# A change to a kernel

A Trainium2 kernel in raw Bass. Each change is traced through the code before it is run; then its result is given, and at the end why.

## The kernel

This version passes the check below. Parts that the changes do not touch are left out, as marked.

~~~python
from contextlib import ExitStack
import math
import numpy as np
import concourse.bass as bass
from concourse import mybir
F32 = mybir.dt.float32
BF16 = mybir.dt.bfloat16
ALU = mybir.AluOpType
ACT = mybir.ActivationFunctionType
X_AXIS = mybir.AxisListType.X
P = 128
T = 2048
NT = T // P
# ... lines 14 to 20 stand in the diff
ET = ED // P
NS = 16
# ... lines 23 to 27 left out
DH = 64
INNER = H * DH
WIN = 32
# ... lines 31 to 38 left out
XRING, PRING = 8, 4
# ... lines 40 to 42 left out
    def up(self):
        self.n += 1
        return 1
class Area:
    def __init__(self, tensor, at=0):
        self.tensor, self.at = tensor, at
    def take(self, *shape):
        n = math.prod(shape[1:])
        here = self.tensor[0:shape[0], self.at:self.at + n]
        self.at += n
        if len(shape) == 3:
            return here.rearrange("p (a b) -> p a b", a=shape[1])
        if len(shape) == 4:
            return here.rearrange("p (a b c) -> p a b c", a=shape[1], b=shape[2])
        return here
# ... lines 58 to 68 left out
def bcast(ap, at, n):
    shape = list(ap.shape)
    return ap.unsqueeze(at).broadcast_to(shape[:at] + [n] + shape[at:])
# ... lines 72 to 77 left out
NV = H0 * DV0
NX = NV + NE + H0
# ... lines 80 to 83 left out
def opening_sp(k):
    S, d, s = k.sy, k.d, k.sem
# ... lines 86 to 88 left out
        here = slice(NT // 2 * q, NT // 2 * (q + 1))
        S.dma_start(k.x0[:, here, :], d["x"].rearrange("(t p) d -> p t d", p=P)[:, here, :]).then_inc(s(f"x{q}"), 16)
    S.dma_start(k.ident[:], d["ident"]).then_inc(s("heads"), 16)
    S.dma_start(k.wqT[:], d["wqT"]).then_inc(s("heads"), 16)
    S.dma_start(k.wvg[:, 0:NV + NE], d["wvg"]).then_inc(s("wv"), 16)
    S.dma_start(k.bv[:], d["bv"].partition_broadcast(P)).then_inc(s("wv"), 16)
# ... lines 95 to 100 stand in the diff
    S.dma_start(k.alog[:], d["alog"].rearrange("(a p) n -> p a n", p=P)).then_inc(s("kept"), 16)
    S.dma_start(k.wout[:], d["wout"].rearrange("(a p) n -> p a n", p=P)).then_inc(s("kept"), 16)
    S.dma_start(k.cols[:], d["cols"]).then_inc(s("kept"), 16)
    load_branch(k)
def opening_pe(k):
    E, s, ps = k.te, k.sem, k.ps
# ... lines 107 to 111 left out
    E.wait_ge(s("heads"), 32)
# ... lines 113 to 119 left out
    for b, heads in zip(HEAD_BANK, THREES):
# ... lines 121 to 132 left out
    for b, tiles in zip(TILE_BANK, THREES):
# ... lines 134 to 136 left out
def opening_act(k):
    A, s, ps = k.ac, k.sem, k.ps
# ... lines 139 to 145 left out
    for b, heads in zip(HEAD_BANK, THREES):
        n, h = len(heads), heads[0]
        of = ps[:, b, 0:n * (P + 1)].rearrange("p (h d) -> p h d", h=n)
        A.wait_ge(s("opening_mm"), h // 3 + 1)
        A.activation(k.G[:, h:h + n, :], of[:, :, 0:P], ACT.Copy, scale=P ** -0.5)
        A.activation(k.wvg[:, NV + NE + h:NV + NE + h + n], of[:, :, P], ACT.Copy, scale=P ** -0.5).then_inc(s("G"), 1)
    A.wait_ge(s("opening_mm"), 7)
    A.activation(k.bias[:], ps[:, 4, 0:2 * H0], ACT.Copy, scale=P ** -0.5).then_inc(s("G"), 1)
    A.wait_ge(s("kept"), 48)
    A.activation(k.alog[:], k.alog[:], ACT.Exp).then_inc(s("a_exp"), 1)
    for b, tiles in zip(TILE_BANK, THREES):
        n, t = len(tiles), tiles[0]
        A.wait_ge(s("val"), t // 3 + 1)
        A.activation(k.raw[:, t:t + n, :], ps[:, b, 0:n * NX].rearrange("p (t d) -> p t d", t=n)[:, :, NV:NX], ACT.Copy).then_inc(s("raw"), 1)
def opening_pool(k):
# ... lines 161 to 170 stand in the diff
    G.tensor_scalar(k.alog[:], k.alog[:], -1.0, None, ALU.mult).then_inc(s("g"), k.g.up())
def opening_dve(k):
    V, s, ps = k.ve, k.sem, k.ps
# ... lines 174 to 184 left out
        ins = V.bn_aggr(mv[:, t, :], stats[:, t, :])
# ... lines 186 to 189 left out
    V.reciprocal(k.st[:, 1, :], k.st[:, 0, :]).then_inc(s("v"), k.v.up())
# ... lines 191 to 195 left out
    V.wait_ge(s("heads"), 32)
    V.tensor_copy(k.identb[:], k.ident[:])
    V.wait_ge(s("wv"), 48)
    V.tensor_copy(k.causal[:], k.causal32[:]).then_inc(s("mask"), 1)
    for b, tiles in zip(TILE_BANK, THREES):
# ... lines 201 to 207 stand in the diff
    V, s = k.ve, k.sem
    V.tensor_reduce(k.g1[:], k.raw[:, :, 0:NE], X_AXIS, ALU.max).then_inc(s("v"), k.v.up())
    V.wait_ge(s("v"), k.v.n)
    V.tensor_tensor(k.g2[:], k.raw[:, :, 0:NE], bcast(k.g1[:], 2, NE), ALU.subtract).then_inc(s("shifted"), 1)
def factor_dve(k):
    V, s = k.ve, k.sem
    V.wait_ge(s("raw"), 6)
    V.tensor_tensor(k.shift[:], k.raw[:, :, NE:NE + H0], bcast(k.bias[:, H0:2 * H0], 1, NT), ALU.add).then_inc(s("v"), k.v.up())
    V.wait_ge(s("v"), k.v.n)
    V.tensor_tensor(k.unit[:], k.shift[:], k.shift[:], ALU.subtract).then_inc(s("v"), k.v.up())
    V.wait_ge(s("v"), k.v.n)
    V.tensor_scalar(k.unit[:], k.unit[:], 1.0, None, ALU.add).then_inc(s("shift"), 1)
def gates_dve(k):
    V, s = k.ve, k.sem
    V.wait_ge(s("gate_exp"), 1)
    V.tensor_reduce(k.g1[:], k.g2[:], X_AXIS, ALU.add).then_inc(s("v"), k.v.up())
    V.wait_ge(s("v"), k.v.n)
    V.reciprocal(k.g1[:], k.g1[:]).then_inc(s("v"), k.v.up())
    yield
    V.wait_ge(s("v"), k.v.n)
    V.tensor_tensor(k.gate[:], k.g2[:], bcast(k.g1[:], 2, NE), ALU.mult).then_inc(s("v"), k.v.up())
# ... lines 229 to 235 stand in the diff
    yield
    V.wait_ge(s("v"), k.v.n)
    V.tensor_tensor(k.cmp2[:], k.cmp2[:], bcast(k.lower[:], 1, NT), ALU.mult).then_inc(s("v"), k.v.up())
# ... lines 239 to 243 left out
    V.tensor_reduce(k.g2[:], k.cmp1[:], X_AXIS, ALU.add).then_inc(s("v"), k.v.up())
# ... lines 245 to 251 left out
    V.tensor_reduce(k.g1[:], k.gate[:], X_AXIS, ALU.add).then_inc(s("v"), k.v.up())
# ... lines 253 to 256 left out
    V.reciprocal(k.g1[:], k.g1[:]).then_inc(s("v"), k.v.up())
    V.wait_ge(s("v"), k.v.n)
    V.tensor_tensor(k.gate[:], k.gate[:], bcast(k.g1[:], 2, NE), ALU.mult).then_inc(s("gate"), 1)
TH = T // 2
NTH = NT // 2
HALF = T // 2 // WIN
NB = 3 * H0
# ... lines 264 to 276 stand in the diff
PAD = KC - 1
class Events:
    def __init__(self, names):
        self.at = {name: i + 1 for i, name in enumerate(names)}
        self.n = 0
    def up(self, name):
# ... lines 283 to 289 stand in the diff
COMBINE = {70: (0, 6), 104: (6, 12)}
COMBINE_LAST = 12
# ... lines 292 to 300 left out
def is_square(b):
    return b >= H0 and BATCH[b][2] == 0
def piece(U):
    b, i = divmod(U, NTH)
    h, half, part = BATCH[b]
    return b, i, part * KB, KB if is_square(b) else (i + 1) * P
def group_of(b):
    h, half, part = BATCH[b]
    return H0 * half + h
def step_of(U):
    V = U - FIRST
    return V // 2 if V >= 0 and V % 2 == 0 else None
SLOTS = []
for U in range(NU):
    SLOTS.append(("piece", U, 0))
    if step_of(U) in VISITS:
        SLOTS.append(("visit", *VISITS[step_of(U)]))
SLOT_OF = {U: z for z, (what, U, i) in enumerate(SLOTS) if what == "piece"}
def beside(U):
# ... lines 320 to 323 left out
    if i < 2 and b + 1 < NB:
        return "queries", group_of(b) + 1, i
    if i >= 2 and tile is not None:
# ... lines 327 to 336 stand in the diff
def scanned_in(j):
    if j is None:
# ... lines 339 to 349 left out
    S, d, s = k.sy, k.d, k.sem
# ... lines 351 to 356 left out
    S, s = k.sy, k.sem
    at = u // NS * CH
# ... lines 359 to 362 left out
    A, s = k.ac, k.sem
# ... lines 364 to 366 left out
        ins = A.activation(k.dc[:, u % 2, a, :], k.dl(u // NS)[:, a, :], ACT.Exp, scale=k.alog[:, a, u % NS:u % NS + 1])
    ins.then_inc(s("decay"), 1)
def unit_inputs(k, u):
    G, s, b = k.gp, k.sem, u % 2
# ... lines 371 to 375 left out
    V, s = k.ve, k.sem
# ... lines 377 to 381 left out
        ins = V.tensor_tensor_scan(h, k.dc[:, b, a, :], h, k.last[:, i, a:a + 1] if c else 0.0, ALU.mult, ALU.add)
# ... lines 383 to 388 left out
def unit_outputs(k, u):
    G, s, b = k.gp, k.sem, u % 2
# ... lines 391 to 393 left out
    G.tensor_tensor(k.hx[:, b, :, :], k.hx[:, b, :, :], bcast(k.bc[:, 1, b, :], 1, ET), ALU.mult).then_inc(s("h_c"), 1)
# ... lines 395 to 397 left out
    S, s, b, t, r = k.sy, k.sem, n % 2, n % NT, n % XRING
    S.dma_start(k.xc[:, r, 0:DH], k.xs[:, t + 1, 0:DH]).then_inc(s(f"xc{b}"), 16)
    S.dma_start(k.xc[1:P, r, DH:P], k.xs[0:P - 1, t + 1, DH:P]).then_inc(s(f"xc{b}"), 16)
    S.dma_start(k.xc[0:1, r, DH:P], k.xs[P - 1:P, t, DH:P]).then_inc(s(f"xc{b}"), 16)
def attention_sp(k):
# ... lines 403 to 424 stand in the diff
    for U in range(NU):
# ... lines 426 to 435 stand in the diff
            fetch_tile(k, 0)
            fetch_tile(k, 1)
        elif j == 46:
            S.wait_ge(s("half_dve"), at["dve"]["conv1"])
            S.wait_ge(s("half_pool"), at["pool"]["tail"])
            S.dma_start(k.wqk[0], d["lwqk"][0, :, :]).then_inc(s("wqk0"), 16)
        elif j == 49:
            S.wait_ge(s("half_act"), at["act"]["xd0"])
            S.dma_start(k.bc_d[:, 0:TH], k.xd[R:RX, :]).then_inc(s("bc_saved"), 16)
# ... lines 445 to 449 left out
def attention_pe(k):
    E, s, ps = k.te, k.sem, k.ps
    gated = Count()
    at = {e: k.ev[e].at for e in k.ev}
    def pair_free(z):
        what, U, i = SLOTS[z]
# ... lines 456 to 458 left out
        E.wait_ge(s("prob"), U + 1)
        what, n, c = beside(U)
        if what == "queries":
            E.wait_ge(s("qp"), 2 * n + c + 1)
        elif what == "experts":
            E.wait_ge(s("xe"), 2 * n + c + 1)
    def queries(group, c, to):
        t0 = group // H0 * TH + c * 512
        E.matmul(to, k.G[:, group % H0, :], k.xnT[:, t0:t0 + 512], start=True, stop=True, skip_group_check=True).then_inc(s("qp_mm"), 1)
    def experts(t, half, to):
# ... lines 469 to 484 stand in the diff
            queries(n, c, ps[:, r + 1, :])
# ... lines 486 to 492 stand in the diff
                mm = E.transpose(to[:, t // 4, t % 4 * P:(t % 4 + 1) * P], k.sa[:, t, :, :].rearrange("p h v -> p (h v)"), k.ident[:])
        elif what == "out":
# ... lines 495 to 497 left out
        elif what == "hat":
            E.wait_ge(s("half_pool"), at["pool"]["hat"])
# ... lines 500 to 522 left out
    def issue(z):
        what, n, i = SLOTS[z]
        if what == "piece":
            scores(n, z)
# ... lines 527 to 579 stand in the diff
    at = {e: k.ev[e].at for e in k.ev}
    def queries(c):
# ... lines 582 to 590 stand in the diff
        V.wait_ge(s("prob"), U + 1)
        if i == 0 and b >= 2:
            V.wait_ge(s("value_mm"), b - 1)
        V.transpose(k.probT[x][:, i * STRIDE[x]:i * STRIDE[x] + nk], k.prob[:, U % 2, 0:nk]).then_inc(s("prob_turned"), 1)
    def moments(i, src):
# ... lines 596 to 598 left out
        ins.then_inc(s("half_dve"), ev.up(f"stats{i}"))
        V.wait_ge(s("half_dve"), ev.n)
# ... lines 601 to 604 left out
        V.tensor_scalar(k.st[:, 3, 0:NTH], mv[:, :, 1], EPS, None, ALU.add).then_inc(s("half_dve"), ev.up(f"var{i}"))
    def conv(a, t):
# ... lines 607 to 615 left out
            ins.then_inc(s("v"), k.v.up())
        else:
# ... lines 618 to 628 stand in the diff
        elif j == 15:
            V.wait_ge(s("half_pool"), at["pool"]["xn"])
            moments(2, k.xn[:, 0:NTH, :])
        elif j in TAP_ROWS:
# ... lines 633 to 643 left out
    for z, (what, U, i) in enumerate(SLOTS):
# ... lines 645 to 652 left out
            next(gates, None)
        if step_of(U) is not None:
# ... lines 655 to 673 stand in the diff
        A.activation(k.qp[:, group % 2, c * 512:(c + 1) * 512], of, ACT.Identity, bias=k.bias[:, h:h + 1]).then_inc(s("qp"), 1)
    def experts(t, half, of):
        A.wait_ge(s("expert_mm"), 2 * t + half + 1)
# ... lines 677 to 695 stand in the diff
            ins = A.activation(k.sqr.rearrange("p t d -> p (t d)"), banks, ACT.Copy)
        elif what == "mo":
            ins = A.activation(k.mo_out[:, 4 * i:4 * i + 4, :].rearrange("p t d -> p (t d)"), banks[:, 0:512], ACT.Copy)
# ... lines 699 to 710 left out
        to = k.work[:, a, :]
# ... lines 712 to 719 left out
        here = k.mneg[:, FIRST + 2 * NTH * h0:FIRST + 2 * NTH * h1]
# ... lines 721 to 738 left out
        for n, (J, heads) in enumerate(COMBINE.items()):
# ... lines 740 to 742 left out
    for z, (what, U, i) in enumerate(SLOTS):
        if what == "visit":
# ... lines 745 to 751 stand in the diff
        elif fill == "experts":
            experts(n, c, of)
        if U == 1:
# ... lines 755 to 764 stand in the diff
        elif U >= FIRST and scanned_in(step_of(U - 1) + 1) is not None:
# ... lines 766 to 773 stand in the diff
    at = {e: k.ev[e].at for e in k.ev}
    combined = Count()
    def values(b):
# ... lines 777 to 783 stand in the diff
            G.wait_ge(s("xe"), 2 * t + half + 1)
            G.wait_ge(s("gate"), 1)
            G.tensor_tensor(here, here, bcast(k.gate[:, t, 4 * half:4 * half + 4], 2, P), ALU.mult).then_inc(s("g"), k.g.up())
# ... lines 787 to 794 left out
        here = k.acc[:, 0:NTH, :] if what == "out" else k.acc[:, 4 * i:4 * i + 4, :]
# ... lines 796 to 804 left out
    def rate(a):
# ... lines 806 to 810 left out
        G.tensor_tensor(x, x, k.work[:, a, :], ALU.add).then_inc(s("half_pool"), ev.up(f"delta{a}"))
    def part_shares(h0, h1):
        e = k.mneg[:, FIRST:NU].rearrange("p (h w i) -> p h w i", w=2, i=NTH)[:, h0:h1]
        more = k.g2[:].rearrange("p t e -> p (t e)")[:, 0:NTH * (h1 - h0)].rearrange("p (h i) -> p h i", i=NTH)
        G.wait_ge(s("prob"), FIRST + 2 * NTH * h1)
        G.wait_ge(s("g"), k.g.n)
        G.tensor_tensor(more, e[:, :, 1, :], e[:, :, 0, :], ALU.subtract).then_inc(s("g"), k.g.up())
        G.wait_ge(s("g"), k.g.n)
# ... lines 819 to 836 stand in the diff
            normal(1, k.xn[:, 0:NTH, :], k.acc[:, 0:NTH, :], "xn")
        elif j == 16:
            normal(2, k.hat, k.xn[:, 0:NTH, :], "hat")
        elif j == 18:
            G.wait_ge(s("small"), 80)
            here = k.acc[:, 0:NTH, :]
            G.tensor_tensor(here, here, k.xn[:, 0:NTH, :], ALU.add).then_inc(s("half_pool"), ev.up("rest1"))
            G.wait_ge(s("half_pool"), ev.n)
            G.tensor_tensor(here, here, bcast(k.bout[:], 1, NTH), ALU.add).then_inc(s("half_pool"), ev.up("rest2"))
            G.memset(k.mxp[:, :, 0:PAD], 0.0).then_inc(s("half_pool"), ev.up("pad"))
        elif j == 24:
            G.wait_ge(s("half_pool"), at["pool"]["xn"])
# ... lines 849 to 853 left out
        elif j in (56, 57):
# ... lines 855 to 865 left out
        for n, (J, (h0, h1)) in enumerate(COMBINE.items()):
# ... lines 867 to 873 stand in the diff
            c = u // NS
# ... lines 875 to 877 left out
    for U in range(NU):
# ... lines 879 to 882 left out
        if j is not None:
# ... lines 884 to 888 left out
            if VISITS.get(j - 1, ("", 0))[0] == "mo":
                output(*VISITS[j - 1])
        if i == 5 and beside(U - 2)[0] == "experts":
# ... lines 892 to 899 stand in the diff
HAT_STEP, SILU_STEPS, FACTOR_STEP, RATE_STEPS = 2, {9: 0, 15: 1}, 16, {17: 0, 18: 1}
assert sum(TAPS.values()) == ET * KC
def conv_share(n):
    done = sum(TAPS[i] for i in TAPS if i < n)
    return [divmod(i, KC) for i in range(done, done + TAPS.get(n, 0))]
# ... lines 905 to 916 stand in the diff
    for q in range(2):
        V.wait_ge(s("out_mm"), q + 1)
        V.tensor_tensor(here[:, 4 * q:4 * q + 4, :], here[:, 4 * q:4 * q + 4, :], acc_from[:, q, :].rearrange("p (t d) -> p t d", d=P), ALU.add).then_inc(s("out_sum"), 1)
def centre_dve(k):
    V, s = k.ve, k.sem
    here, xn, st = k.acc[:, NTH:NT, :], k.xn[:, NTH:NT, :], k.st[:, :, 0:NTH]
    V.wait_ge(s("out_sum"), 2)
    V.tensor_reduce(st[:, 0, :], here, X_AXIS, ALU.add).then_inc(s("v"), k.v.up())
# ... lines 925 to 927 left out
    V.tensor_tensor(xn, here, bcast(st[:, 1, :], 2, P), ALU.add).then_inc(s("ln_centred"), 1)
def variance_dve(k):
    V, s, st = k.ve, k.sem, k.st[:, :, 0:NTH]
# ... lines 931 to 938 left out
def normal_dve(k):
    V, s = k.ve, k.sem
    xn, st = k.xn[:, NTH:NT, :], k.st[:, :, 0:NTH]
# ... lines 942 to 944 left out
    V.tensor_tensor(k.hat, xn, bcast(st[:, 2, :], 2, P), ALU.mult).then_inc(s("hat"), 1)
def conv_dve(k, a, t):
    V, s = k.ve, k.sem
# ... lines 948 to 951 left out
        ins = V.tensor_scalar(y, x[:, 0:TH], k.taps[:, a, 0:1], k.cols[:, 6 + a:7 + a], ALU.mult, ALU.add)
    else:
        V.wait_ge(s("v"), k.conv_at)
        ins = V.scalar_tensor_tensor(y, x[:, t:t + TH], k.taps[:, a, t:t + 1], y, ALU.mult, ALU.add)
# ... lines 956 to 993 left out
    what = (("up1", 8), ("up2", 9), ("turn_normal", 6), ("up0", 7))[n % 4]
# ... lines 995 to 1003 left out
    S, d, s, b = k.sy, k.d, k.sem, l % 2
# ... lines 1005 to 1012 left out
    S, d, s = k.sy, k.d, k.sem
# ... lines 1014 to 1056 left out
        at = slice((c - NCH // 2) * CH, (c - NCH // 2 + 1) * CH)
# ... lines 1058 to 1135 left out
def transformer_pe(k):
    E, s, ps = k.te, k.sem, k.ps
# ... lines 1138 to 1146 left out
        at = ("q", "k").index(what) * INNER
        to = pair((what, n), *until)
# ... lines 1149 to 1154 left out
        to = pair(("rows_" + what, n), *((what + "T", n + 1),) if what == "q" or (n + 1) % FRAME == 0 else (("halo", halos(n + 1)),))
# ... lines 1156 to 1167 left out
    def scores_first(n):
        to = pair(("scores", n), ("weighed", n + 1))
        for w in range(4):
            for o in range(2):
                here, of = slice(o * DH, (o + 1) * DH), o * DH + (WIN if w else 0)
                E.matmul(to[WIN * w:WIN * (w + 1), o, :], k.identb[here, of:of + WIN], k.band[here, 0 if n % NT == 0 else 1, :], start=True, stop=False,
                         skip_group_check=True)
# ... lines 1175 to 1183 left out
        to = pair((place, n), ("folded", 2 * l + half + 1))
# ... lines 1185 to 1190 left out
    def mix(n):
        to = [pair((f"mix{i}", n), ("mixT", 2 * n + i + 1)) for i in range(2)]
# ... lines 1193 to 1195 left out
        for half in range(2):
            for w in range(4):
                at = slice(WIN * w, WIN * (w + 1))
                of = k.xc[at, n % XRING, :] if half == 0 else k.xp[at, n % PRING, :]
# ... lines 1200 to 1202 left out
    def side(n):
# ... lines 1204 to 1212 left out
        to = pair(("side", n), *until)
# ... lines 1214 to 1219 left out
        if n in CHUNK_OUT:
            E.wait_ge(s("y_gated"), CHUNK_OUT[n] - NCH // 2 + 1)
            for t in range(2):
                for a in range(ET):
                    mm = E.matmul(to[:, 0, (1 + t) * P:(2 + t) * P], k.yg[:, a, t * P:(t + 1) * P], k.wout[:, a, :], start=a == 0, stop=a == ET - 1,
                                  skip_group_check=True)
# ... lines 1226 to 1238 left out
    def up(m, j, to):
        o, w = FCH[j]
        E.wait_ge(s("xfT"), m + 1)
        l = m // (NT // 4)
        E.wait_ge(s(f"wf{l % 2}"), 96 * (l // 2 + 1))
        E.matmul(to[0:w, 0, :], k.w1[:, l % 2, FI + o:FI + o + w], k.xfT[:], start=True, stop=True)
        E.matmul(to[0:w, 1, :], k.w1[:, l % 2, o:o + w], k.xfT[:], start=True, stop=True).then_inc(s("up_mm"), 1)
    def down(m, to):
        E.wait_ge(s("hv"), 3 * m + 3)
        for t in range(4):
            for j, w in enumerate(FROWS):
                mm = E.matmul(to[:, 0, t * P:(t + 1) * P], k.hv[0:w, j, t * P:(t + 1) * P], k.w2[0:w, m // (NT // 4) % 2, j, :], start=j == 0, stop=j == 2,
                              skip_group_check=True)
        mm.then_inc(s("down_mm"), 1)
    def down_last(j):
        w = FROWS[j]
        to = pair(("down_last", 0)) if j == 0 else ps[:, 2 * k.pair["down_last", 0]:2 * k.pair["down_last", 0] + 2, :]
        E.wait_ge(s("hv"), 3 * LAST_FOUR + j + 1)
        for t in range(4):
            mm = E.matmul(to[:, 0, t * P:(t + 1) * P], k.hv[0:w, j, t * P:(t + 1) * P], k.w2[0:w, (L - 1) % 2, j, :], start=j == 0 and t == 0, stop=j == 2,
                          skip_group_check=True)
# ... lines 1260 to 1262 left out
        what, m = forward_step(n)
# ... lines 1264 to 1285 left out
        to = pair(("turn_sa", 0), ("turned_out", TURNED + 2))
# ... lines 1287 to 1292 left out
        to = pair(("out", 0), ("out_sum", 2))
# ... lines 1294 to 1300 left out
        to = pair(("extra", HAT_STEP), ("turned_out", TURNED + 4))
# ... lines 1302 to 1307 left out
        to = pair((place, n), ("in_out", 2 * IN_ORDER.index(m) + 2))
# ... lines 1309 to 1312 left out
        to = pair(("late", n), ("xd_out", 2))
# ... lines 1314 to 1319 left out
        to = pair(("late", n), ("dt_out", a + 1))
# ... lines 1321 to 1355 left out
        for place, l, half in FOLDS.get(n, ()):
# ... lines 1357 to 1368 left out
def transformer_act(k):
    A, s, ps = k.ac, k.sem, k.ps
# ... lines 1371 to 1399 left out
        to = k.wvo[:, l % 2, :, :].rearrange("p (o j) n -> p o j n", o=2)[:, :, 4 * half:4 * half + 4, :]
# ... lines 1401 to 1406 left out
    def keys_out(n):
        b = n % 2
        of = flat("rows_k", n).rearrange("p (j n) -> p j n", n=P)
# ... lines 1410 to 1418 left out
    def probs(n, o):
        of = pair("scores", n)[:, o, :]
# ... lines 1421 to 1456 left out
    def projected_in(place, n, m):
        for q in range(2):
            of = pair(place, n)[:, q, :]
# ... lines 1460 to 1479 left out
        to = k.dec[:, 0:TH]
        A.activation(to, k.delta[:, a, :], ACT.Abs).then_inc(s("dt_abs"), 1)
        A.wait_ge(s("dt_abs"), a + 1)
        A.activation(to, to, ACT.Exp, scale=-1.0).then_inc(s("a"), k.a.up())
        A.wait_ge(s("a"), k.a.n)
        A.activation(to, to, ACT.Ln, bias=1.0).then_inc(s("log1p"), 1)
# ... lines 1486 to 1530 left out
        for place, l, half in FOLDS.get(n, ()):
            folded(place, n, l, half)
        what, m = forward_step(n)
# ... lines 1534 to 1552 left out
def transformer_dve(k):
    V, s, ps = k.ve, k.sem, k.ps
# ... lines 1555 to 1557 left out
    def heads(*key):
        return pair(*key).rearrange("p a (h d) -> p (a h) d", d=DH)
    def top(n):
# ... lines 1561 to 1617 left out
        here = k.accf[:, 4 * q:4 * q + 4, :]
# ... lines 1619 to 1622 left out
        here = k.accf[:, NT - 4:NT, :]
# ... lines 1624 to 1627 left out
        here = k.accf[:, NT - 4:NT, :]
# ... lines 1629 to 1685 left out
        what, m = forward_step(n)
# ... lines 1687 to 1705 left out
def transformer_pool(k):
    G, s = k.gp, k.sem
# ... lines 1708 to 1737 left out
    def normal(what, n):
        w = 0 if what == "q" else 1
        of = k.rot[:, n % 2, w, 0, :].rearrange("p (h d) -> p h d", d=DH)
# ... lines 1741 to 1761 left out
        here = k.acc[:, NTH:NT, :]
# ... lines 1763 to 1788 left out
    for n in range(LAST_STEP):
# ... lines 1790 to 1810 left out
        if n in (3, 4):
# ... lines 1812 to 1814 left out
            rest = k.g.n
# ... lines 1816 to 1824 left out
    S, s = k.sy, k.sem
# ... lines 1826 to 1829 left out
def build(nc, d, out):
    k = Kernel(nc, d, out)
    with ExitStack() as ctx:
        def sb(name, shape, dt=F32, c=ctx):
            return c.enter_context(nc.sbuf_tensor(name, shape, dt))
        k.ps = ctx.enter_context(nc.psum_tensor("ps", [P, 8, 512], F32))
        k.ident, k.identb = sb("ident", [P, P]), sb("identb", [P, P], BF16)
        k.acc, k.ys, k.xs, k.st = sb("acc", [P, NT, P]), sb("ys", [P, NT + 1, P]), sb("xs", [P, NT + 2, P]), sb("st", [P, 4, NT])
        k.xn = k.ys[:, 1:NT + 1, :]
        k.x0 = k.xs[:, 1:NT + 1, :]
        k.last, k.tail, k.half = sb("last", [P, NS, ET]), sb("tail", [P, ET, PAD]), sb("half", [P, 1])
# ... lines 1841 to 1844 left out
        area, k.xc = sb("area", [P, AREA]), sb("xc", [P, XRING, P])
        branch_weights(k, sb)
        wqk0 = sb("wqk0", [P, ET * (PAD + TH)])
# ... lines 1848 to 1863 stand in the diff
            k.sa, k.saT = k.work[:, 0, :].rearrange("p (g h v) -> p g h v", g=NTH, h=H0), k.work[:, 1, :]
            k.cmp1, k.cmp2 = (k.work[:, i, :].rearrange("p (t a b) -> p t a b", t=NT, a=NE) for i in range(2))
            k.raw = k.work[:, 0, 0:NT * (NE + H0)].rearrange("p (t i) -> p t i", t=NT)
            k.wqT, k.wkT, k.G = (sb(n, [P, H0, w], c=c) for n, w in (("wqT", P), ("wkT", P + 1), ("G", P)))
            k.bqk, k.bias, k.bprod, k.ones0 = sb("bqk", [P, H0, 2], c=c), sb("bias", [P, 2 * H0], c=c), sb("bprod", [P, H0], c=c), sb("ones0", [P, P], c=c)
            k.shift = k.unit = sb("shift", [P, NT, H0], c=c)
            k.causal, k.causal32 = sb("causal", [P, P], BF16, c=c), sb("causal32", [P, P], c=c)
            k.we, k.lower = sb("we", [P, NE * P], c=c), sb("lower", [P, NE, NE], c=c)
# ... lines 1872 to 1880 stand in the diff
            k.mxp = wqk0[:].rearrange("p (a t) -> p a t", a=ET)
            k.hat, k.mxT = k.y0[:, 0, :].rearrange("p (t d) -> p t d", d=P), k.y0[:, 1, :]
# ... lines 1883 to 1940 left out
def constants():
# ... lines 1942 to 1945 left out
    half = np.arange(0, DH, 2, dtype=np.float64)
# ... lines 1947 to 1949 left out
    scale = base[None, :] ** (pos / (WIN // 2))
# ... lines 1951 to 1956 left out
    turn = np.zeros((2 * DH, 2 * DH))
    fac = base ** (FRAME * P / (WIN // 2))
    for h in range(2):
        for f in range(DH):
# ... lines 1961 to 1967 stand in the diff
    rows = [np.where(keep & ((j >= WIN) | (q % DH >= WIN)), 0.0, -1e30), np.where(keep, 0.0, -1e30)]
    c["band"] = np.stack([np.tile(x, (1, 8)) for x in rows], 1).astype(np.float32)
# ... lines 1970 to 2008 left out
~~~

## The check

Each version is built for the chip and then run in the instruction-level simulator with its race detector on. The run must end, and the outputs must be finite and agree with the reference within bounds. A version can fail by a data race, a semaphore race, a deadlock, NaN or inf, wrong values, a read of memory that it has not written, or a refusal by the build. The simulator fills memory that was never written with NaN and refuses most reads of bytes that still belong to an earlier tile.

## Change 1, to the kernel above

~~~diff
--- before.py
+++ after.py
@@ -14,7 +14,6 @@
 EPS = 1e-5
 H0 = 16
 DV0 = 8
-VW = DV0 + 1
 KB = 1024
 NE = 8
 ED = 256
@@ -95,6 +94,7 @@
     S.dma_start(k.causal32[:], d["causal"]).then_inc(s("wv"), 16)
     S.dma_start(k.lower[:], d["lower"].partition_broadcast(P)).then_inc(s("rest"), 16)
     S.dma_start(k.pick[:], d["pick"]).then_inc(s("rest"), 16)
+    S.dma_start(k.own[:], d["own"]).then_inc(s("rest"), 16)
     S.dma_start(k.bp[:], d["bp"].partition_broadcast(P)).then_inc(s("rest"), 16)
     S.dma_start(k.we[:].rearrange("p (e m) -> p e m", e=NE), d["we"].rearrange("e d m -> d e m")).then_inc(s("rest"), 16)
     S.dma_start(k.wp, d["wp"]).then_inc(s("rest"), 16)
@@ -161,10 +161,8 @@
     G, s = k.gp, k.sem
     G.memset(k.xs[:, 0, :], 0.0)
     G.memset(k.xs[:, NT + 1, :], 0.0)
-    G.memset(k.valL[:, :, :, DV0], 1.0)
-    G.memset(k.vb[:], 0.0).then_inc(s("g"), k.g.up())
     G.wait_ge(s("ln_part"), NT // 4)
-    G.wait_ge(s("rest"), 80)
+    G.wait_ge(s("rest"), 96)
     G.tensor_tensor(k.x0, k.x0, bcast(k.bp[:], 1, NT), ALU.add).then_inc(s("g"), k.g.up())
     G.memset(k.half[:], -0.5)
     G.wait_ge(s("a_exp"), 1)
@@ -201,7 +199,7 @@
         n, t = len(tiles), tiles[0]
         V.wait_ge(s("opening_mm"), 8 + t // 3)
         for i in tiles:
-            ins = V.tensor_tensor(k.valL[:, i, :, 0:DV0], ps[:, b, (i - t) * NX:(i - t) * NX + NV].rearrange("p (h v) -> p h v", h=H0),
+            ins = V.tensor_tensor(k.valL[:, :, i, :], ps[:, b, (i - t) * NX:(i - t) * NX + NV].rearrange("p (h v) -> p h v", h=H0),
                                   k.bv[:].rearrange("p (h v) -> p h v", h=H0), ALU.add)
         ins.then_inc(s("val"), 1)
 def logits_dve(k):
@@ -229,7 +227,7 @@
     yield
     mine, other = bcast(k.gate[:], 3, NE), bcast(k.gate[:], 2, NE)
     V.wait_ge(s("v"), k.v.n)
-    V.wait_ge(s("rest"), 80)
+    V.wait_ge(s("rest"), 96)
     V.tensor_tensor(k.cmp1[:], other, mine, ALU.is_gt)
     yield
     V.tensor_tensor(k.cmp2[:], other, mine, ALU.is_equal).then_inc(s("v"), k.v.up())
@@ -264,13 +262,8 @@
 BATCH = [(h, 0, 0) for h in range(H0)] + [(h, 1, part) for h in range(H0) for part in range(2)]
 NU = NTH * NB
 FIRST = NTH * H0
-TURNS = [list(range(b, min(b + 3, H0))) for b in range(0, H0, 3)] + [list(range(b, min(b + 3, NB))) for b in range(H0, NB, 3)]
-LAST_OF = {turn[-1]: n for n, turn in enumerate(TURNS)}
-TURN_OF = {b: n for n, turn in enumerate(TURNS) for b in turn}
-PLACE = {b: j for turn in TURNS for j, b in enumerate(turn)}
-FIRST_TURNS = TURN_OF[H0 - 1] + 1
-VB = 2 * VW + WIN
 STRIDE = (KB, KB - P)
+PAIRS = 3
 CH = 256
 NCH = T // CH
 UNITS = NCH * NS
@@ -283,7 +276,7 @@
         self.n += 1
         assert self.at[name] == self.n, name
         return 1
-VISITS = {7: ("sa", 0), 9: ("out", 0), 17: ("hat", 0), 19: ("in", 0), 21: ("in", 1), 23: ("in", 2), 25: ("in", 3), 47: ("xd", 0), 50: ("dt", 0), 52: ("dt", 1),
+VISITS = {8: ("sa", 0), 10: ("out", 0), 17: ("hat", 0), 19: ("in", 0), 21: ("in", 1), 23: ("in", 2), 25: ("in", 3), 47: ("xd", 0), 50: ("dt", 0), 52: ("dt", 1),
           98: ("mo", 0), 127: ("mo", 1)}
 FIRST_SCAN = 61
 TAP_ROWS = range(22, 45)
@@ -327,10 +320,10 @@
         return "experts", tile, i - 2
     return None, 0, 0
 def shares(b):
-    return (5, 5, 5, 5, 6, 6) if is_square(b) else (2, 4, 5, 6, 7, 8)
+    return (4, 4, 4, 5, 5, 5, 5) if is_square(b) else (2, 3, 4, 5, 5, 6, 7)
 def value_steps(U):
     b, i = divmod(U, NTH)
-    if b == 0 or not 1 <= i <= 6:
+    if b == 0 or i == 0:
         return range(0)
     n = shares(b)
     return range(sum(n[:i - 1]), sum(n[:i]))
@@ -403,22 +396,20 @@
     S, d, s = k.sy, k.d, k.sem
     at = {e: k.ev[e].at for e in k.ev}
     def save_values(heads, half):
+        S.wait_ge(s("val"), 6 if half else 3)
         tiles = slice(NTH * half, NTH * (half + 1))
-        S.wait_ge(s("val"), 6 if half else 3)
-        for h in heads:
-            S.dma_start(k.v_d[h, half].rearrange("c a n -> (c a) n"), k.valL[:, tiles, h, :]).then_inc(s("vd"), 16)
+        S.dma_start(k.v_d[heads, half].rearrange("h c a n -> (c a) h n"), k.valL[:, heads, tiles, :].rearrange("p h t v -> p h (t v)")).then_inc(s("vd"), 16)
     def stage_values(b):
         h, half, part = BATCH[b]
         if b >= 2:
             S.wait_ge(s("vb"), b - 1)
         for c in range(4):
             S.dma_start(k.staged[WIN * c:WIN * (c + 1), b % 2, :, :], k.v_d[h, part].rearrange("c a n -> a c n")).then_inc(s(f"staged{b % 2}"), 16)
-    S.wait_ge(s("g"), 1)
-    save_values(range(2), 0)
-    S.wait_ge(s("vd"), 32)
+    save_values(slice(0, 2), 0)
+    S.wait_ge(s("vd"), 16)
     stage_values(0)
     stage_values(1)
-    save_values(range(2, H0), 0)
+    save_values(slice(2, H0), 0)
     S.dma_start(k.rotary[:], d["rotary"]).then_inc(s("qks"), 16)
     S.dma_start(k.qks[:].rearrange("p a b -> p (a b)"), d["qks"][0].partition_broadcast(P)).then_inc(s("qks"), 16)
     S.dma_start(k.turn[:], d["turn"]).then_inc(s("fixed"), 16)
@@ -426,10 +417,10 @@
         b, i, j = *divmod(U, NTH), step_of(U)
         if i == 2 and b + 2 < NB:
             if b == 0:
-                S.wait_ge(s("vd"), 16 * H0)
-                save_values(range(H0), 1)
+                S.wait_ge(s("vd"), 32)
+                save_values(slice(0, H0), 1)
             elif b == H0 - 1:
-                S.wait_ge(s("vd"), 32 * H0)
+                S.wait_ge(s("vd"), 48)
             stage_values(b + 2)
         if j == 26:
             S.wait_ge(s("half_pool"), at["pool"]["first"])
@@ -469,16 +460,16 @@
         E.matmul(to, k.xnT[:, t * P:(t + 1) * P], k.we[:, half * 512:(half + 1) * 512], start=True, stop=True, skip_group_check=True).then_inc(s("expert_mm"), 1)
     def scores(U, z):
         b, i, k0, nk = piece(U)
-        group, r = group_of(b), 2 * (z % 2)
+        group, r = group_of(b), 2 * (z % PAIRS)
         E.wait_ge(s("qp"), 2 * group + i // 4 + 1)
-        diag = not is_square(b)
+        masked = (nk - P) // 512 if BATCH[b][2] else None
+        if masked is not None:
+            o = (nk - P) % 512
+            E.matmul(ps[:, r + masked, o:o + P], k.identb[:], k.causal[:], start=True, stop=False, skip_group_check=True)
         for o in range(0, nk, 512):
             w = min(512, nk - o)
             mm = E.matmul(ps[:, r + o // 512, 0:w], k.qp[:, group % 2, i * P:(i + 1) * P], k.xnT[:, k0 + o:k0 + o + w],
-                          start=True, stop=not (o + w == nk and diag), skip_group_check=True)
-        if diag:
-            j, o = (nk - P) // 512, (nk - P) % 512
-            mm = E.matmul(ps[:, r + j, o:o + P], k.identb[:], k.causal[:], start=False, stop=True, skip_group_check=True)
+                          start=o // 512 != masked, stop=True, skip_group_check=True)
         mm.then_inc(s("score"), 1)
         what, n, c = beside(U)
         if what == "queries":
@@ -486,7 +477,7 @@
         elif what == "experts":
             experts(n, c, ps[:, r + 1, :])
     def visit(what, i, z):
-        to = ps[:, 2 * (z % 2):2 * (z % 2) + 2, :]
+        to = ps[:, 2 * (z % PAIRS):2 * (z % PAIRS) + 2, :]
         if what == "sa":
             E.wait_ge(s("half_dve"), at["dve"]["sa"])
             for t in range(NTH):
@@ -527,53 +518,55 @@
         else:
             visit(n, i, z)
     def values(b, steps):
-        x, j, turn = b % 2, PLACE[b], TURN_OF[b]
+        x = b % 2
         if not steps:
             return
         if steps[0] == 0:
             E.wait_ge(s("vb"), b + 1)
             E.wait_ge(s("prob_turned"), NTH * (b + 1))
-            if j == 0 and turn:
-                E.wait_ge(s("oL"), turn)
+            if b >= 2:
+                E.wait_ge(s("oL"), b - 1)
         for f in steps:
             c, i0 = f % 4, 0 if is_square(b) else f // 4
-            for q in range(4):
-                at = slice(WIN * q, WIN * (q + 1))
-                if i0 == NTH - 1:
-                    o = i0 * STRIDE[x] + WIN * f
-                    of = k.probT[x][at, o:o + WIN]
-                else:
-                    of = k.probT[x][at, 0:NTH * STRIDE[x]].rearrange("p (i n) -> p i n", i=NTH)[:, i0:NTH, WIN * f:WIN * (f + 1)]
-                mm = E.matmul(ps[WIN * c:WIN * (c + 1), 4 + q, WIN * i0:WIN * NTH], k.vb[at, x, NTH * c + f // 4, VB - WIN - VW * j:VB - VW * j], of,
-                              start=j == 0 and f < 4, stop=b in LAST_OF and f >= HALF - 4, skip_group_check=True)
+            if i0 == NTH - 1:
+                o = i0 * STRIDE[x] + WIN * f
+                of = k.probT[x][:, o:o + WIN]
+            else:
+                of = k.probT[x][:, 0:NTH * STRIDE[x]].rearrange("p (i n) -> p i n", i=NTH)[:, i0:NTH, WIN * f:WIN * (f + 1)]
+            mm = E.matmul(ps[WIN * c:WIN * (c + 1), 6 + x, WIN * i0:WIN * NTH], k.vb[:, x, NTH * c + f // 4, :], of, start=f < 4, stop=f >= HALF - 4,
+                          skip_group_check=True)
         if steps[-1] == HALF - 1:
             mm.then_inc(s("value_mm"), 1)
-    def gather(turn):
-        E.wait_ge(s("ot"), turn + 1)
+    def gather(b):
+        E.wait_ge(s("ot"), b + 1)
         for i in range(NTH):
-            mm = E.matmul(ps[:, 4, 256 + 3 * VW * i:256 + 3 * VW * (i + 1)], k.oT[:, i, :, :].rearrange("p q n -> p (q n)"), k.pick[:], start=True, stop=True,
-                          skip_group_check=True)
+            for q in range(4):
+                mm = E.matmul(ps[WIN * q:WIN * (q + 1), 6 + b % 2, 256 + DV0 * i:256 + DV0 * (i + 1)], k.oT[:, b % 2, WIN * i:WIN * (i + 1)],
+                              k.pick[:, DV0 * q:DV0 * (q + 1)], start=True, stop=True, skip_group_check=True)
         mm.then_inc(s("pick_mm"), 1)
     queries(0, 0, ps[:, 5, :])
     E.wait_ge(s("G"), 7)
     queries(0, 1, ps[:, 4, :])
     E.wait_ge(s("mask"), 1)
     E.wait_ge(s("raw"), 2)
-    E.wait_ge(s("rest"), 80)
+    E.wait_ge(s("rest"), 96)
     issue(0)
     E.wait_ge(s("raw"), 4)
     issue(1)
     E.wait_ge(s("raw"), 6)
+    E.wait_ge(s("qp"), 2)
+    issue(2)
     for z, (what, U, i) in enumerate(SLOTS):
         if what == "piece" and U >= NTH:
             values(U // NTH - 1, value_steps(U))
-        if z + 2 < len(SLOTS):
+        if z + PAIRS < len(SLOTS):
             pair_free(z)
-            issue(z + 2)
-        if what == "piece" and U % NTH == NTH - 1 and U // NTH - 1 in LAST_OF:
-            gather(LAST_OF[U // NTH - 1])
+            issue(z + PAIRS)
+        if what == "piece" and U % NTH == 1 and U // NTH >= 2:
+            gather(U // NTH - 2)
+    gather(NB - 2)
     values(NB - 1, range(HALF))
-    gather(len(TURNS) - 1)
+    gather(NB - 1)
 def attention_dve(k):
     V, s, ps = k.ve, k.sem, k.ps
     ev = k.ev["dve"]
@@ -582,9 +575,13 @@
         V.wait_ge(s("qp_mm"), c + 1)
         V.tensor_scalar(k.qp[:, 0, c * 512:(c + 1) * 512], ps[:, 5 - c, :], k.bias[:, 0:1], None, ALU.add).then_inc(s("qp"), 1)
     def top(U, z):
-        nk, r = piece(U)[3], 2 * (z % 2)
+        nk, r = piece(U)[3], 2 * (z % PAIRS)
+        of = ps[:, r:r + 2, :].rearrange("p a b -> p (a b)")[:, 0:nk]
         V.wait_ge(s("score"), U + 1)
-        V.tensor_reduce(k.mneg[:, U:U + 1], ps[:, r:r + 2, :].rearrange("p a b -> p (a b)")[:, 0:nk], X_AXIS, ALU.max, negate=True).then_inc(s("top"), 1)
+        if U < FIRST:
+            V.tensor_tensor(of[:, nk - P:nk], of[:, nk - P:nk], k.causal32[:], ALU.add).then_inc(s("v"), k.v.up())
+            V.wait_ge(s("v"), k.v.n)
+        V.tensor_reduce(k.mneg[:, U:U + 1], of, X_AXIS, ALU.max, negate=True).then_inc(s("top"), 1)
     def turn_probs(U):
         b, i, k0, nk = piece(U)
         x = b % 2
@@ -618,11 +615,11 @@
             ins.then_inc(s("half_dve"), ev.up(f"conv{a}"))
     def branch(j):
         if j == 5:
-            V.wait_ge(s("oL"), FIRST_TURNS)
-            V.reciprocal(k.rec0, k.oL1[:, :, :, DV0]).then_inc(s("half_dve"), ev.up("rec"))
-        elif j == 6:
+            V.reciprocal(k.rec0, k.dsum[:, 0:FIRST].rearrange("p (h i) -> p h i", i=NTH)).then_inc(s("half_dve"), ev.up("rec"))
+        elif j == 7:
             V.wait_ge(s("half_dve"), at["dve"]["rec"])
-            V.tensor_tensor(k.sa.rearrange("p g h v -> p h g v"), k.oL1[:, :, :, 0:DV0], bcast(k.rec0, 3, DV0), ALU.mult).then_inc(s("half_dve"), ev.up("sa"))
+            V.wait_ge(s("oL"), H0)
+            V.tensor_tensor(k.sa.rearrange("p g h v -> p h g v"), k.oL1, bcast(k.rec0, 3, DV0), ALU.mult).then_inc(s("half_dve"), ev.up("sa"))
         elif j == 12:
             V.wait_ge(s("half_pool"), at["pool"]["acc0"])
             moments(1, k.acc[:, 0:NTH, :])
@@ -655,19 +652,21 @@
             branch(step_of(U))
         elif U >= FIRST and scanned_in(step_of(U - 1)) is not None:
             unit_scan(k, scanned_in(step_of(U - 1)))
+    V.wait_ge(s("combined"), 2 * len(COMBINE) + 4)
+    V.reciprocal(k.rec0, k.dsum[:, FIRST:NU].rearrange("p (h w i) -> p h w i", w=2, i=NTH)[:, :, 0, :]).then_inc(s("v"), k.v.up())
 def attention_act(k):
     A, s, ps = k.ac, k.sem, k.ps
     ev = k.ev["act"]
     at = {e: k.ev[e].at for e in k.ev}
     def exp(U, z):
         b, i, k0, nk = piece(U)
-        r, (h, half, part) = 2 * (z % 2), BATCH[b]
+        r, (h, half, part) = 2 * (z % PAIRS), BATCH[b]
         g = NTH * half + i
         A.wait_ge(s("top"), U + 1)
         if U >= 2:
             A.wait_ge(s("prob_turned"), U - 1)
         A.activation(k.prob[:, U % 2, 0:nk], ps[:, r:r + 2, :].rearrange("p a b -> p (a b)")[:, 0:nk], ACT.Exp,
-                     bias=k.mneg[:, U:U + 1], scale=k.unit[:, g, h:h + 1]).then_inc(s("prob"), 1)
+                     bias=k.mneg[:, U:U + 1], scale=k.unit[:, g, h:h + 1], accum_out=k.dsum[:, U:U + 1]).then_inc(s("prob"), 1)
     def queries(group, c, of):
         A.wait_ge(s("qp_mm"), 2 * group + c + 1)
         h = group % H0
@@ -677,19 +676,18 @@
         if t:
             A.wait_ge(s("acc"), t)
         A.activation(k.xe[:, 4 * half:4 * half + 4, :].rearrange("p e m -> p (e m)"), of, ACT.Copy).then_inc(s("xe"), 1)
-    def values_out(turn):
-        A.wait_ge(s("value_mm"), TURNS[turn][-1] + 1)
-        if turn:
-            A.wait_ge(s("pick_mm"), turn)
-        A.activation(k.oT.rearrange("p i q n -> p q i n"), ps[:, 4:8, 0:WIN * NTH].rearrange("p q (i n) -> p q i n", n=WIN), ACT.Copy).then_inc(s("ot"), 1)
-    def gathered(turn):
-        n, first = len(TURNS[turn]), TURNS[turn][0]
-        to = k.oL1[:, first:first + n] if first < H0 else k.oL2[:, first - H0:first - H0 + n]
-        A.wait_ge(s("pick_mm"), turn + 1)
-        A.activation(to.rearrange("p j i v -> p i j v"), ps[:, 4, 256:256 + 3 * VW * NTH].rearrange("p (i j v) -> p i j v", i=NTH, v=VW)[:, :, 0:n, :], ACT.Copy).then_inc(s("oL"), 1)
+    def values_out(b):
+        A.wait_ge(s("value_mm"), b + 1)
+        if b >= 2:
+            A.wait_ge(s("pick_mm"), b - 1)
+        A.activation(k.oT[:, b % 2, :], ps[:, 6 + b % 2, 0:WIN * NTH], ACT.Copy).then_inc(s("ot"), 1)
+    def gathered(b):
+        to = k.oL1[:, b] if b < H0 else k.oL2[:, b - H0]
+        A.wait_ge(s("pick_mm"), b + 1)
+        A.activation(to.rearrange("p i v -> p (i v)"), ps[:, 6 + b % 2, 256:256 + DV0 * NTH], ACT.Copy).then_inc(s("oL"), 1)
     def visit(what, i, z):
         A.wait_ge(s("half_pe"), at["pe"][f"{what}{i}"])
-        banks = ps[:, 2 * (z % 2):2 * (z % 2) + 2, :].rearrange("p a b -> p (a b)")
+        banks = ps[:, 2 * (z % PAIRS):2 * (z % PAIRS) + 2, :].rearrange("p a b -> p (a b)")
         if what == "sa":
             ins = A.activation(k.saT, banks, ACT.Copy)
         elif what == "out":
@@ -745,7 +743,7 @@
             visit(U, i, z)
             continue
         exp(U, z)
-        of = ps[:, 2 * (z % 2) + 1, :]
+        of = ps[:, 2 * (z % PAIRS) + 1, :]
         fill, n, c = beside(U)
         if fill == "queries":
             queries(n, c, of)
@@ -755,10 +753,10 @@
             A.wait_ge(s("shifted"), 1)
             A.activation(k.g2[:], k.g2[:], ACT.Exp).then_inc(s("gate_exp"), 1)
         b, i = divmod(U, NTH)
-        if i == NTH - 1 and b - 1 in LAST_OF:
-            values_out(LAST_OF[b - 1])
-        elif i == 0 and b - 2 in LAST_OF:
-            gathered(LAST_OF[b - 2])
+        if i == 0 and b >= 2:
+            values_out(b - 2)
+        elif i == 2 and b >= 2:
+            gathered(b - 2)
         j = step_of(U)
         if j is not None:
             branch(j)
@@ -766,8 +764,10 @@
             A.wait_ge(s("half_pool"), at["pool"]["du"])
             unit_decay(k, scanned_in(step_of(U - 1) + 1))
     weights(len(COMBINE) + 1, COMBINE_LAST, H0)
-    values_out(len(TURNS) - 1)
-    gathered(len(TURNS) - 1)
+    values_out(NB - 2)
+    gathered(NB - 2)
+    values_out(NB - 1)
+    gathered(NB - 1)
 def attention_pool(k):
     G, s = k.gp, k.sem
     ev = k.ev["pool"]
@@ -777,7 +777,8 @@
         G.wait_ge(s(f"staged{b % 2}"), 64 * (b // 2 + 1))
         if b >= 2:
             G.wait_ge(s("value_mm"), b - 1)
-        G.tensor_copy(k.vb[:, b % 2, :, 2 * VW:3 * VW], k.staged[:, b % 2, :, :].rearrange("p c (t v) -> p (c t) v", v=VW)).then_inc(s("vb"), 1)
+        G.tensor_tensor(k.vb[:, b % 2, :, :].rearrange("p f (q v) -> p f q v", q=4), bcast(k.staged[:, b % 2, :, :].rearrange("p c (t v) -> p (c t) v", v=DV0), 2, 4),
+                        bcast(bcast(k.own[:], 1, HALF), 3, DV0), ALU.mult).then_inc(s("vb"), 1)
     def expert(t):
         for half in range(2):
             here = k.xe[:, 4 * half:4 * half + 4, :]
@@ -819,18 +820,21 @@
         G.tensor_scalar(e[:, :, 0, :], more, 0.0, None, ALU.min)
         ins = G.tensor_scalar(e[:, :, 1, :], more, -1.0, 0.0, ALU.mult, ALU.min)
         ins.then_inc(s("shares"), 1)
-    def combine(n, h0, h1, turns):
-        w = k.mneg[:, FIRST + 2 * NTH * h0:FIRST + 2 * NTH * h1]
+    def combine(n, h0, h1, done):
+        here = slice(FIRST + 2 * NTH * h0, FIRST + 2 * NTH * h1)
+        w, total = k.mneg[:, here], k.dsum[:, here]
         o = k.oL2[:, 2 * h0:2 * h1]
         both = o.rearrange("p b i v -> p (b i) v")
-        parts = o.rearrange("p (h w) i v -> p h w (i v)", w=2)
+        parts, totals = o.rearrange("p (h w) i v -> p h w (i v)", w=2), total.rearrange("p (h w i) -> p h w i", w=2, i=NTH)
         G.wait_ge(s("weights"), n)
-        G.wait_ge(s("oL"), turns)
-        G.tensor_tensor(both, both, bcast(w, 2, VW), ALU.mult).then_inc(s("combined"), combined.up())
+        G.tensor_tensor(total, total, w, ALU.mult)
+        G.wait_ge(s("oL"), done)
+        G.tensor_tensor(both, both, bcast(w, 2, DV0), ALU.mult).then_inc(s("combined"), combined.up())
         G.wait_ge(s("combined"), combined.n)
+        G.tensor_tensor(totals[:, :, 0, :], totals[:, :, 0, :], totals[:, :, 1, :], ALU.add)
         G.tensor_tensor(parts[:, :, 0, :], parts[:, :, 0, :], parts[:, :, 1, :], ALU.add).then_inc(s("combined"), combined.up())
     def branch(j):
-        if j == 10:
+        if j == 11:
             G.wait_ge(s("acc"), NTH)
             output("out", 0)
         elif j == 13:
@@ -867,7 +871,7 @@
             if j == J:
                 part_shares(h0, h1)
             elif j == J + 2:
-                combine(n + 1, h0, h1, TURN_OF[H0 + 2 * h1 - 1] + 1)
+                combine(n + 1, h0, h1, H0 + 2 * h1)
     def outputs(u):
         unit_outputs(k, u)
         if u % NS == NS - 1:
@@ -892,8 +896,8 @@
             expert(beside(U - 2)[1])
     part_shares(COMBINE_LAST, H0)
     output("mo", 1)
-    combine(len(COMBINE) + 1, COMBINE_LAST, H0 - 1, TURN_OF[NB - 3] + 1)
-    combine(len(COMBINE) + 1, H0 - 1, H0, len(TURNS))
+    combine(len(COMBINE) + 1, COMBINE_LAST, H0 - 1, NB - 2)
+    combine(len(COMBINE) + 1, H0 - 1, H0, NB)
 TURNED = NT // 4
 TAPS = {4: 3, 5: 3, 6: 3, 7: 3, 8: 3, 9: 3, 10: 2, 11: 3, 12: 3, 13: 2, 14: 2}
 IN_EXTRA, IN_LATE, IN_ORDER = {3: 2, 4: 3}, {3: 0, 4: 1}, (0, 2, 1, 3)
@@ -905,12 +909,9 @@
 def heads_dve(k):
     V, s = k.ve, k.sem
     o = k.oL2.rearrange("p (h w) i v -> p h w i v", w=2)
-    V.wait_ge(s("combined"), 2 * len(COMBINE) + 4)
-    V.reciprocal(k.rec0, o[:, :, 0, :, DV0]).then_inc(s("v"), k.v.up())
-    V.wait_ge(s("v"), k.v.n)
     for q in range(2):
         to = slice(4 * q, 4 * q + 4)
-        V.tensor_tensor(k.sa[:, to, :, :].rearrange("p g h v -> p h g v"), o[:, :, 0, to, 0:DV0], bcast(k.rec0[:, :, to], 3, DV0), ALU.mult).then_inc(s("sa"), 1)
+        V.tensor_tensor(k.sa[:, to, :, :].rearrange("p g h v -> p h g v"), o[:, :, 0, to, :], bcast(k.rec0[:, :, to], 3, DV0), ALU.mult).then_inc(s("sa"), 1)
 def residual_dve(k, acc_from):
     V, s, here = k.ve, k.sem, k.acc[:, NTH:NT, :]
     V.wait_ge(s("acc"), NT)
@@ -1848,16 +1849,16 @@
         k.wqk = [wqk0[:, 0:2 * INNER]]
         k.rotary, k.qks, k.turn = sb("rotary", [P, FRAME, 4, DH]), sb("qks", [P, 4, DH]), sb("turn", [P, P])
         k.wp, k.rec0 = sb("wp", [P, P])[:], sb("rec0", [P, H0, NTH])[:]
-        k.v_d = nc.dram_tensor("values_scratch", [H0, 2, 4, WIN, NTH * VW], F32).ap()
+        k.v_d = nc.dram_tensor("values_scratch", [H0, 2, 4, WIN, NTH * DV0], F32).ap()
         with ExitStack() as c:
             k.xnT = sb("xnT", [P, T], c=c)
             k.wvg, k.bv, k.bp = (sb(n, [P, w], c=c) for n, w in (("wvg", NX), ("bv", P), ("bp", P)))
             here = Area(area)
-            k.valL = here.take(P, NT, H0, VW)
-            k.oL1 = here.take(P, H0, NTH, VW)
+            k.valL = here.take(P, H0, NT, DV0)
+            k.oL1 = here.take(P, H0, NTH, DV0)
             here = Area(area)
             k.y0, k.delta = here.take(P, ET, TH), here.take(P, ET, TH)
-            k.oL2, k.work = here.take(P, 2 * H0, NTH, VW), here.take(P, ET, TH)
+            k.oL2, k.work = here.take(P, 2 * H0, NTH, DV0), here.take(P, ET, TH)
             k.probT = [here.take(P, NTH * KB), here.take(P, NTH * STRIDE[1] + P)]
             assert here.at <= AREA
             k.sqr = k.delta[:, 1, :].rearrange("p (t d) -> p t d", d=P)
@@ -1872,9 +1873,10 @@
             k.gate, k.g1, k.g2 = sb("gate", [P, NT, NE], c=c), sb("g1", [P, NT], c=c), sb("g2", [P, NT, NE], c=c)
             k.xe = sb("xe", [P, NE, P], c=c)
             k.qp, k.prob = sb("qp", [P, 2, TH], c=c), sb("prob", [P, 2, KB], c=c)
-            k.mneg, k.vb, k.staged = sb("mneg", [P, NU], c=c), sb("vb", [P, 2, HALF, VB], c=c), sb("staged", [P, 2, 4, NTH * VW], c=c)
-            k.oT = k.xn[:, NTH:NT, :].rearrange("p i (q n) -> p i q n", n=WIN)
-            k.pick = sb("pick", [P, 3 * VW], c=c)
+            k.mneg, k.dsum = sb("mneg", [P, NU], c=c), sb("dsum", [P, NU], c=c)
+            k.vb, k.staged = sb("vb", [P, 2, HALF, WIN], c=c), sb("staged", [P, 2, 4, NTH * DV0], c=c)
+            k.oT = k.xn[:, NTH:NTH + 4, :].rearrange("p (b i) n -> p b (i n)", b=2)
+            k.pick, k.own = sb("pick", [P, WIN], c=c), sb("own", [P, 4], c=c)
             k.xd, k.mo_out = k.we[0:RX, :], k.we[:].rearrange("p (t d) -> p t d", d=P)
             k.bc = k.xe[:].rearrange("p e m -> p (e m)").rearrange("p (w b t) -> p w b t", w=2, b=2)
             k.mu, k.mz = (w[:].rearrange("p h d -> p (h d)")[:, 0:ET * TH].rearrange("p (a t) -> p a t", a=ET) for w in (k.wqT, k.wkT))
@@ -1961,7 +1963,8 @@
             o = h * DH
             turn[o + f, o + f] = np.cos(phi[f]) * fac[f]
             turn[o + (f + DH // 2) % DH, o + f] = sign[f] * np.sin(phi[f]) * fac[f]
-    c["pick"] = np.tile(np.eye(32, 3 * VW, dtype=np.float32), (4, 1))
+    c["pick"] = np.tile(np.eye(WIN, dtype=np.float32), (4, 1))
+    c["own"] = np.repeat(np.eye(4, dtype=np.float32), WIN, axis=0)
     c["turn"] = turn.astype(np.float32)
     i, j = q % WIN, np.arange(DH)[None, :]
     keep = (j <= i + WIN) & (j >= i)
~~~

### Trace

1. The hunks in order.
- `VW` goes.
- `k.own` is loaded on `rest`; its waits go from 80 to 96.
- The memsets of `valL` ones and of `vb` go, with their `g` increment.
- `valL` becomes [P,H0,NT,DV0].
- `TURNS` and its tables go; `PAIRS = 3` arrives.
- Two visits move by one step; `shares` covers i=1..7.
- `save_values` is one DMA per call; the `vd` counts change.
- `scores` puts the mask first, only for part 1; DVE adds `causal32` for U<FIRST.
- `values`/`gather` use banks 6 and 7 per batch.
- `exp` gains `accum_out=k.dsum`.
- `combine` also weighs `dsum`; the last reciprocal moves to the end of `attention_dve`.
- Layouts of `oL1`, `oL2`, `vb`, `staged`, `oT`, `pick`, `own`.

2. `rest` increments: lower, pick, own, bp, we, wp are six DMAs, so 96. PE, DVE and Pool wait for 96. Pool's wait precedes its use of `own`. Removing the `g` increment is matched by `k.g.up()` counting; the one printed numeric wait, `S.wait_ge(s("g"), 1)`, goes too.

3. Values through DRAM. `valL[:, heads, tiles, :]` is [P,2,8,8] for the first call, and (t v) merges since tiles are adjacent. The target `h c a n -> (c a) h n` is [128,2,64]. The `vd` values run 16, 32, 48. Staging batches 0 and 1 waits for 16; batch 2 waits for 32; batch 17, the first with part 1, is staged at b=15 after 48. Each read is of a saved half.

4. Is `vb` right? `staged` holds key a of block (c,t) in every quadrant. `vb[p, c*8+t, q*8+v] = staged * own[p,q]`, where `own` is 1 for p//32 == q. Shapes are [P,32,4,8] on all three operands. For key block f, index `NTH*c + f//4` with c=f%4 is the token block 4t+c. All 32 columns are written, so the dropped zero memset leaves no unwritten bytes.

5. The value matmul. `probT` holds 32x32 transposed blocks: partition 32q+a, column n of query 32q+n. Contracting over 128 partitions with `own`-masked weights gives row q*8+v for quadrant q only. Output is 32 partitions at 32c, columns 32*i0 to 256. `start=f < 4` touches each c once, with f//4=0, thus all 256 columns. Later f add. The gather contracts (c,q,v) against `pick`, `eye(32)` tiled four times, columns 8q to 8q+8, giving 32 rows n at partition 32q. That is the sum over c for query 32q+n.

6. Can a gather's start clear a live accumulation? The Trainium skill's PSUM page says a starting matmul clears the written bits of the whole bank on its quadrants. `gather(b-2)` runs on batch b, i=1, in bank 6+b%2; the live group then is `values(b-1)`, in the other bank. `values(b)` begins on batch b+1 and waits for `oL` b-1, which is `gathered(b-2)`. Closed, also for ACT reads meeting PE writes in one bank.

7. Mask order. For part 1, i=5: nk=768, masked=1, o=128. The mask starts bank r+1 on columns 128 to 256, then the score matmul with start False overwrites columns 0 to 128, whose bits are clear, and adds on the rest. Bank r starts True. For U<FIRST, DVE adds `causal32`, waited for under `wv` 48, in fp32 in place; one input is PSUM and one SBUF. The reduce follows a wait on `v`, and ACT waits for `top`. Extra fills go in bank r+1 only for i<=3, where nk<=512 keeps DVE in bank r.

8. Three pairs: banks 0 to 5. Queries of group 0 use banks 5 and 4; `issue(2)` takes 4 and 5 after `qp` 2, which DVE signals after reading them. Bank 6 and 7 use follows `raw` 6. Slot z+3 follows `pair_free(z)`, and DVE, ACT and PE all index z%PAIRS. The `qp` rewrite by ACT follows `top` of a later batch, hence earlier scores, as matmuls complete in order.

9. Deadlock by earlier issue of visits? `sa` follows U=144, so it is issued on iteration 142; it needs DVE's j=7 at U=142, which needs `oL` 16, from ACT at U=138, whose gather is at 137. `out` (U=148) is issued at 146; `saT` comes after exp 144. `hat` is issued at 160 and needs Pool at U=160, fed by DVE at 158. `mo` 127 is issued at 380, with scores 381 and 382 already out. Pool's exact place for `values(b)` is left out, but its `value_mm` b-1 arises at iteration (b-1,7), which depends on none of Pool's later work.

10. Counts. Shares: 4+4+4+5+5+5+5 = 32 and 2+3+4+5+5+6+7 = 32 = HALF. PE gathers 0..45 in the loop, then 46 and 47; ACT matches with `values_out` before each. `values(47)` waits for `oL` 46, given at (47,2). `oT` slot reuse waits for `pick_mm` b-1.

11. `dsum`. Columns 0..127 are written by U=127; DVE's `turn_probs(127)` waits for `prob` 128 before j=5. It replaces the ones column. In `combine`, the unsignalled `total` multiply precedes, on Pool, the multiply whose `combined` is waited for, so the total add is ordered after it, partition by partition on the same core. `done` is H0+2*h1: 28, 40, 46, 48, matching one `oL` per batch. `combined` ends at 8 and DVE waits for 8.

12. Is `rec0` safe in `heads_dve`, which lost its waits? The reciprocal increments `v` at the end of `attention_dve`; the use comes in a later phase with no printed wait in between. The Trainium skill's VectorE page warns that same-engine read after write needs a semaphore or an intervening operation. The phase boundary before `heads_dve` is left out. `c` frees buffers that later phases reuse from other engines, which needs a join there; the printed lines show no failing path.

13. Space. Area: `valL` 0..2048, `oL1` 2048..3072; `hat` and `mxT` overlay `valL` after `vd` 48 has passed through staging to Pool. `oL1` sits in `delta[0]`, rewritten only after the `sa` read. Totals shrink: `vb` loses 1152 floats against 384 for `dsum`.

14. Nothing printed leads to a failure. The riskiest access is the `rec0` read in `heads_dve`, resting on an unseen boundary; next is the reuse of banks 6 and 7, closed by `E.wait_ge(s("oL"), b - 1)`. The forecast is a pass.

Verdict before the run: it passes the check (chance of passing: 82 in 100).

### Result

The version passed the check. It also gave the right result on a Trainium2 chip.

## Why change 1 passed

A near version failed with a data race:

~~~text
RaceCondition: Serialization hazard (Pool instruction with Q7 core 2 reading SBUF partitions 32-47 then Pool instruction with Q7 core 0 reading SBUF partitions 32-47): the earlier instruction is Pool instruction #21 and engine Pool is only synchronized with Pool instructions through #20 when the current instruction issues; two Q7 cores both reading, or both writing, the same 16 SBUF partitions at the same time can corrupt data and hang the Pool engine (seen on trn2 hardware). Make the Pool engine wait for the earlier instruction's completion before it issues the current one.
Earlier instruction:
[cut]
~~~

From that version to this one (the hunks that bear on the fault; 3 others are left out):

~~~diff
--- before.py
+++ after.py
@@ -95,4 +95,5 @@
     S.dma_start(k.lower[:], d["lower"].partition_broadcast(P)).then_inc(s("rest"), 16)
     S.dma_start(k.pick[:], d["pick"]).then_inc(s("rest"), 16)
+    S.dma_start(k.own[:], d["own"]).then_inc(s("rest"), 16)
     S.dma_start(k.bp[:], d["bp"].partition_broadcast(P)).then_inc(s("rest"), 16)
     S.dma_start(k.we[:].rearrange("p (e m) -> p e m", e=NE), d["we"].rearrange("e d m -> d e m")).then_inc(s("rest"), 16)
@@ -778,9 +778,6 @@
         if b >= 2:
             G.wait_ge(s("value_mm"), b - 1)
-        for q in range(4):
-            at = slice(WIN * q, WIN * (q + 1))
-            ins = G.tensor_copy(k.vb[at, b % 2, :, DV0 * q:DV0 * (q + 1)], k.staged[at, b % 2, :, :].rearrange("p c (t v) -> p (c t) v", v=DV0))
-        ins.then_inc(s("vb"), 1)
-        G.wait_ge(s("vb"), b + 1)
+        G.tensor_tensor(k.vb[:, b % 2, :, :].rearrange("p f (q v) -> p f q v", q=4), bcast(k.staged[:, b % 2, :, :].rearrange("p c (t v) -> p (c t) v", v=DV0), 2, 4),
+                        bcast(bcast(k.own[:], 1, HALF), 3, DV0), ALU.mult).then_inc(s("vb"), 1)
     def expert(t):
         for half in range(2):
@@ -1880,5 +1877,5 @@
             k.vb, k.staged = sb("vb", [P, 2, HALF, WIN], c=c), sb("staged", [P, 2, 4, NTH * DV0], c=c)
             k.oT = k.xn[:, NTH:NTH + 4, :].rearrange("p (b i) n -> p b (i n)", b=2)
-            k.pick = sb("pick", [P, WIN], c=c)
+            k.pick, k.own = sb("pick", [P, WIN], c=c), sb("own", [P, 4], c=c)
             k.xd, k.mo_out = k.we[0:RX, :], k.we[:].rearrange("p (t d) -> p t d", d=P)
             k.bc = k.xe[:].rearrange("p e m -> p (e m)").rearrange("p (w b t) -> p w b t", w=2, b=2)
@@ -1968,4 +1965,5 @@
             turn[o + (f + DH // 2) % DH, o + f] = sign[f] * np.sin(phi[f]) * fac[f]
     c["pick"] = np.tile(np.eye(WIN, dtype=np.float32), (4, 1))
+    c["own"] = np.repeat(np.eye(4, dtype=np.float32), WIN, axis=0)
     c["turn"] = turn.astype(np.float32)
     i, j = q % WIN, np.arange(DH)[None, :]
~~~

The easiest place to break was Pool's `values(b)`, where each quadrant of `vb` needs its own eight columns. The line that keeps it right is the single `G.tensor_tensor(k.vb[:, b % 2, :, :]...` multiplied by `own`. All three operands start at partition 0 and span 128, so core 2 always handles partitions 32-47, as it does in other full-height Pool instructions.

The near version used four `G.tensor_copy` on `at = slice(WIN * q, WIN * (q + 1))`. Q7 cores are counted from the operand's start partition, so the copy at partition 32 gives 32-47 to core 0. The message names core 2 reading 32-47 in Pool instruction #21, then core 0 reading them, with Pool synchronized only through #20. A 32-partition copy has no core 2, so #21 is a taller instruction before the copies. The pair is cut, but of the Pool instructions that the repair removes only the `q = 1` copy starts at partition 32, so it is the later one. Its closing `G.wait_ge(s("vb"), b + 1)` comes after the copies and cannot order them behind #21.

The deciding rule comes from the message: two cores must not both read, or both write, the same 16 partitions unordered. `own`, loaded from `np.repeat(np.eye(4...), WIN, axis=0)`, is 1 only in the matching quadrant, so the full-height product gives the same columns. The chip run was also right.

The trace in hindsight. The forecast was right. Step 4 came nearest to the deciding point: it showed full-height operands of shape [P,32,4,8] and the masking by `own`. It did not ask which Q7 core serves which partitions, so the hazard the near version met was never weighed; step 11's "on the same core" touched it for `combine` only. Step 12 (the boundary before `heads_dve`) rested on left-out lines, step 9 on Pool's unseen place for `values(b)`, step 7 on the partly unseen `beside` for "only for i<=3", and step 13 on unseen writers of `delta`. The pass settles those doubts for the simulator, and the chip run gave the right result.

To carry over. When a Pool instruction is split by partition quadrant or merged again, check each operand's start partition against the preceding Pool instructions: where both read, or both write, the same 16 partitions, a different start puts another Q7 core on them, and then, if the two are unordered, a completion wait or an explicit drain is needed before the later one.
